# A change to a kernel

A Trainium2 kernel in raw Bass. Each change is traced through the code before it is run; then its result is given, and at the end why.

## The inputs

The reference program's inputs, by name, type and shape:

~~~text
x: float32 [16, 100, 256]
ctx_768: float32 [16, 361, 192]
mask_BxS2_bf1: bool [16, 361]
L0_attn_Wqkv: float32 [768, 256]
L0_attn_bqkv: float32 [768]
L0_attn_Wr: float32 [257, 16]
L0_attn_br: float32 [257]
L0_xattn_W_Q: float32 [256, 256]
L0_xattn_W_K: float32 [192, 256]
L0_xattn_W_V: float32 [192, 256]
L0_xattn_W_O: float32 [256, 256]
L0_xattn_ln_lat_g: float32 [256]
L0_xattn_ln_lat_b: float32 [256]
L0_xattn_ln_in_g: float32 [192]
L0_xattn_ln_in_b: float32 [192]
L0_ffn_U1: float32 [256, 64]
L0_ffn_V1: float32 [64, 1024]
L0_ffn_b1: float32 [1024]
L0_ffn_U2: float32 [1024, 64]
L0_ffn_V2: float32 [64, 256]
L0_ffn_b2: float32 [256]
L1_attn_qkv_w: float32 [768, 256]
L1_attn_qkv_b: float32 [768]
L1_attn_out_w: float32 [256, 256]
L1_attn_out_b: float32 [256]
L1_xattn_Wq: float32 [256, 256]
L1_xattn_Wk: float32 [192, 256]
L1_xattn_Wv: float32 [192, 256]
L1_xattn_Wo: float32 [256, 256]
L1_ffn_router_w: float32 [8, 256]
L1_ffn_router_b: float32 [8]
L1_ffn_w_up: float32 [8, 512, 256]
L1_ffn_w_down: float32 [8, 256, 512]
L1_ffn_shared_w_up: float32 [1, 512, 256]
L1_ffn_shared_w_down: float32 [1, 256, 512]
~~~

## The kernel

This version passes the check below. Parts that the changes do not touch are left out, as marked.

~~~python
from contextlib import ExitStack
import concourse.bass as bass
from concourse import mybir
from concourse.alu_op_type import AluOpType as ALU
ACT = mybir.ActivationFunctionType
AX = mybir.AxisListType.X
F32, BF16, U8 = mybir.dt.float32, mybir.dt.bfloat16, mybir.dt.uint8
F32R = mybir.dt.float32r
B, T, D = 16, 100, 256
S, DC = 361, 192
G = 4
GT = G * T
C = D // 128
CK = DC // 2
JT = [(0, 128), (128, 128), (256, S - 256)]
FF, RANK = 1024, 64
E, F = 8, 512
NE = E + 1
FC = F // 128
NR = 257
# ... lines 21 to 24 left out
PIECES = [0, 0, 1, 0, 2, 1]
WPIECES = [0, 1, 0, 2, 0, 1]
NSTACK = 16 * len(PIECES)
WSLOTS = 3
LAG = 3
# ... lines 30 to 39 stand in the diff
def nth(ring, phase, i):
    before = 0
    for name, uses in USES[ring].items():
        if name == phase:
            assert i < uses, (ring, phase, i)
            return before + i + 1
        before += uses
    raise KeyError(phase)
# ... lines 48 to 76 left out
class Self:
    heads, scale, hgs, keys, tiles, lead = 16, 0.25, 4, T, [(0, T)], 2
    def __init__(self, phase, relative, steps, last, then):
        self.p, self.relative, self.steps, self.last, self.then = phase, relative, steps, last, then
class Cross:
    keys, tiles, relative, last = S, JT, False, {}
    def __init__(self, phase, pre, heads, scale, masked, lead, steps):
        self.p, self.pre, self.heads, self.scale, self.masked = phase, pre, heads, scale, masked
        self.hgs, self.lead, self.steps = heads // 4, lead, steps
CROSS1 = Cross("C1", "P1", 8, float(32 ** -0.5), False, 1, C1_STEPS)
CROSS4 = Cross("C4", "P4", 16, 0.25, True, 2, C4_STEPS)
SELF0, SELF3 = Self("S0", True, S0_STEPS, S0_LAST, CROSS1), Self("S3", False, S3_STEPS, S3_LAST, CROSS4)
# ... lines 89 to 105 left out
def decoder(nc, a, out):
    with ExitStack() as ctx:
        def sb(name, shape, dt=F32):
            return ctx.enter_context(nc.sbuf_tensor(name, shape, dt))
# ... lines 110 to 113 left out
        def sem(name):
            return ctx.enter_context(nc.semaphore(name))
# ... lines 116 to 126 left out
        u2, v2 = sb("u2", [128, FF // 128, 128]), sb("v2", [128, D])
        b1c, one64 = sb("b1c", [128, FF // 128]), sb("one64", [128, 1])
        rw, rb = sb("rw", [128, C, E]), sb("rb", [T, E])
        rank8 = sb("rank8", [T, E])
        sele = sb("sele", [128, E, 128])
        ident = sb("ident", [128, 128])
        identb = sb("identb", [128, 128], BF16)
        mask16, mask32 = sb("mask16", [128, 8]), sb("mask32", [128, 4])
        negones = sb("negones", [T, 128], BF16)
        ones32 = sb("ones32", [128, 32])
        neghalf = sb("neghalf", [128, 4])
        alibi = sb("alibi", [T, 16, T], BF16)
# ... lines 139 to 154 left out
        oT = sb("oT", [128, 4, T])
        rec = sb("rec", [T, 16])
        o = sb("o", [T, D])
        onT = sb("onT", [128, C, T])
        y = sb("y", [T, 2, D])
        bn6 = sb("bn6", [128, 4, 6])
        mv = sb("mv", [128, 4, 3, 2])
        vare = sb("vare", [128, 4, 3])
        rstd = sb("rstd", [128, 4, 3])
        UNION = 51200
        union, union_r = sb_both("union", [128, UNION // 4])
# ... lines 166 to 183 left out
        vx = region(8672, 128, [2, 3, 512], F32)
        cT = region(20960, CK, [2, 2, S], F32)
        cx = region(26736, 128, [2, 3, DC], F32)
# ... lines 187 to 190 left out
        qtok = region(1600, 128, [GT], F32)
# ... lines 192 to 202 left out
        qp_dram = nc.dram_tensor("q_pieces", (3, D, GT), BF16).ap()
        banks = {r: [ctx.enter_context(nc.psum_tensor(f"{r}_{i}", [128, 512], F32)) for i in range(n)]
                 for r, n in DEPTH.items()}
        def bank(ring, n):
            return banks[ring][(n - 1) % DEPTH[ring]]
# ... lines 208 to 213 stand in the diff
            group_sems.append(s)
            return s
# ... lines 216 to 222 stand in the diff
        half_in = [gsem(f"half_in{i}") for i in range(2 * WSLOTS)]
        down_used = gsem("down_used")
        half_hi, half_lo = gsem("half_hi"), gsem("half_lo")
        x_hi, x_lo = gsem("x_hi"), gsem("x_lo")
        hid_hi_made = gsem("hid_hi_made")
        hid_lo_made = gsem("hid_lo_made")
        pieces_made = gsem("pieces_made")
        kTb_made = gsem("kTb_made")
        qbdb_made = gsem("qbdb_made")
        qbd_made = gsem("qbd_made")
        dshift_made = gsem("dshift_made")
        var_made = gsem("var_made")
        rstd_made = gsem("rstd_made")
        ln_done = gsem("ln_done")
        z_made = gsem("z_made")
        cz_made = gsem("cz_made")
        bias_made = gsem("bias_made")
# ... lines 240 to 254 stand in the diff
        s0_fills = [("content", 0), ("content", 1), ("content", 2), ("rows", 0), ("rows", 1)]
        for u in range(4 * G):
            s0_fills += [("content", u + 3)] if u + 3 < 4 * G else []
            s0_fills += [("rows", u + 2)] if u + 2 < 4 * G else []
        def pa_content(b, hg):
            return nth("pa", "S0", 7 + s0_fills.index(("content", 4 * b + hg)))
# ... lines 261 to 269 left out
        def wait_half_used(engine, k):
# ... lines 271 to 273 left out
            else:
                engine.wait_ge(full["pb"], nth("pb", "M5", e * FC + FC - 1))
        def half_parts(k):
            return wh_slots[k // 2 % WSLOTS][:, k % 2, :], experts_r[:, k // 2 % WSLOTS, k % 2 * 1024:(k % 2 + 1) * 1024]
        def kv_fill(L, b, ring, i):
            per = USES[ring][L.pre]
            if b == 0:
                return nth(ring, L.pre, i)
            return nth(ring, L.p, (2 if ring == "pk0" else 0) + (b - 1) * per + i)
# ... lines 283 to 298 stand in the diff
                for t, n in ((u1, "u1"), (v1, "v1"), (u2, "u2"), (v2, "v2"), (b1c, "b1c")):
                    act.dma_start(t[:], a[n]).then_inc(w_ffn, 16)
                act.dma_start(wqkv[3][:], a["wqkv3"]).then_inc(w_self3, 16)
                act.dma_start(bqk[3][:], a["bqk3"]).then_inc(w_self3, 16)
# ... lines 303 to 308 stand in the diff
                act.dma_start(colmask[0:S - 256, 2, :], a["maskT"][256:S, :]).then_inc(w_cross4, 16)
                act.dma_start(rowmask[:], a["mask"].rearrange("b s -> (b s)").partition_broadcast(T)).then_inc(w_cross4, 16)
# ... lines 311 to 314 left out
            def _(dve):
                nc.vector.memset(negones[:], -1.0).then_inc(made, 1)
                nc.vector.memset(ones32[:], 1.0).then_inc(made, 1)
# ... lines 318 to 324 stand in the diff
                pick = union[0:R, 300:303]
                hb = union[0:R, 400:400 + 130].bitcast(BF16)[:, 0:NR]
                mb = union[0:R, 600:600 + 130].bitcast(BF16)[:, 0:NR]
                lb = union[0:R, 800:800 + 130].bitcast(BF16)[:, 0:NR]
                r = union[0:R, 1000:1000 + NR]
# ... lines 330 to 340 left out
                nc.vector.tensor_scalar(r, hb, pick[:, 0:1], None, ALU.mult).then_inc(made, 1)
                dve.wait_ge(made, 12)
                nc.vector.scalar_tensor_tensor(out=r2, in0=mb, scalar=pick[:, 1:2], in1=r, op0=ALU.mult, op1=ALU.add).then_inc(made, 1)
                dve.wait_ge(made, 13)
                nc.vector.scalar_tensor_tensor(out=wstack[:], in0=lb, scalar=pick[:, 2:3], in1=r2, op0=ALU.mult, op1=ALU.add).then_inc(made, 1)
                dve.wait_ge(made, 14)
        with nc.Fori(0, B // G, 1) as g:
# ... lines 348 to 354 stand in the diff
                    sync.dma_start(qp_dram.rearrange("s (c p) t -> p s c t", p=128), pieces[:]).then_inc(pieces_out, 16)
                    sync.wait_ge(pieces_out, 16)
                    for s, piece in enumerate(PIECES):
                        sync.dma_start(qstack[16 * s:16 * s + 16], qp_dram[piece].rearrange("(h d) t -> d h t", d=16)).then_inc(qstack_in, 16)
                    for b in range(G):
                        if b < 2:
                            sync.wait_ge(full["pa"], nth("pa", "S0", 6))
                        else:
                            sync.wait_ge(full["pk1"], kv_fill(CROSS1, b - 2, "pk1", 0))
                            sync.wait_ge(full["pk0"], kv_fill(CROSS1, b - 2, "pk0", 0))
# ... lines 365 to 370 stand in the diff
                        src = a["ctxT"][bass.ds(g * G + b, 1)].rearrange("a d s -> (a d) s")
                        sync.dma_start(cT[:, b % 2, :, :], src.rearrange("(k p) s -> p k s", p=CK)).then_inc(cT_in[b % 2], 16)
                    for k in range(2 * WSLOTS, 2 * NE):
                        wait_half_used(sync, k - 2 * WSLOTS)
                        sync.dma_start(half(k), a["experts"][k // 2][:, k % 2 * 1024:(k % 2 + 1) * 1024]).then_inc(half_in[k % (2 * WSLOTS)], 16)
# ... lines 376 to 382 stand in the diff
                    def claim(ring, n):
                        if n > DEPTH[ring]:
                            pe.wait_ge(done[ring], n - DEPTH[ring])
                        return bank(ring, n)
                    def transpose_x(ph, src, ready, counts):
                        for b in range(G):
                            pe.wait_ge(ready, counts[b])
                            for c, ring in enumerate(("pk0", "pk1")):
                                n = nth(ring, ph, 0)
                                p = claim(ring, n) if b == 0 else bank(ring, n)
                                last = nc.tensor.transpose(p[:, b * T:(b + 1) * T], src[:, b, c * 128:(c + 1) * 128], ident[0:T, 0:T])
                                if b == G - 1:
                                    last.then_inc(full[ring], 1)
                    def wait_xT(ph):
                        pe.wait_ge(done["pk0"], nth("pk0", ph, 0))
                        pe.wait_ge(done["pk1"], nth("pk1", ph, 0))
# ... lines 399 to 411 left out
                    def positions():
                        pe.wait_ge(qstack_in, 16 * len(PIECES))
                        pe.wait_ge(pool_step, 1)
                        for k in range(13):
                            ring = "pa" if k % 2 == 0 else "pb"
# ... lines 417 to 448 left out
                    def values(L, b, i):
                        wv_l = wv[1] if L is CROSS1 else wv[4]
                        n = kv_fill(L, b, "pk1", (1 if L is CROSS1 else 0) + i)
                        p = claim("pk1", n)
                        j0, J = JT[i]
                        for k in range(2):
                            last = mm(p[0:J, 0:D], cT[:, b % 2, k, j0:j0 + J], wv_l[:, k, :], start=(k == 0), stop=(k == 1))
                        last.then_inc(full["pk1"], 1)
                    def content(b, hg):
                        pe.wait_ge(qbd_made, QBD["S0"] + b + 1)
                        mm(claim("pa", pa_content(b, hg))[0:T, 0:4 * T], kT[:, hg // 2, b * T:(b + 1) * T], qbd[:, b % 2, hg * 4 * T:(hg + 1) * 4 * T],
                           start=True, stop=True).then_inc(full["pa"], 1)
                    def rows(L, b, hg):
                        s = b % 2
                        if L.relative:
                            pe.wait_ge(done["pa"], pa_content(b, hg))
                            p = claim("pa", pa_max(L, b, hg))
                            for h in range(4):
                                last = nc.tensor.transpose(p[0:T, h * T:(h + 1) * T], s0[:, s, 4 * hg + h, :], ident[0:T, 0:T])
# ... lines 468 to 474 stand in the diff
                            h = 4 * hg + u
                            last = mm(p[:, u * T:(u + 1) * T], qbdb[:, s, h * T:h * T + 128], kTb[:, h // 8, b * T:(b + 1) * T],
                                      start=False, stop=True, skip_group_check=True)
# ... lines 478 to 484 stand in the diff
                        s, d = b % 2, hg_of(L, b, hg)
                        if not L.relative:
                            pe.wait_ge(qbd_made, QBD[L.p] + b + 1)
                        j0, J = L.tiles[j]
                        p = claim("pb", pb_exp(L, b, hg, j))[0:J, 0:4 * T]
# ... lines 490 to 499 left out
                        mm(p, negones[:, 0:J], dshift[:, d % 4, :], start=False, stop=True).then_inc(full["pb"], 1)
# ... lines 501 to 528 left out
                    def epilogue(L, li, b, part):
                        per = 1 if L.relative else 3
# ... lines 531 to 567 left out
                    def attention(L, li):
# ... lines 569 to 586 left out
                        times_v(L, G - 1, L.hgs - 1)
                        for part in range(3):
# ... lines 589 to 599 stand in the diff
                    pe.wait_ge(w_cross1, 96)
                    attention(SELF0, 0)
                    transpose_x("X1", z, z_made, [b + 1 for b in range(G)])
                    wait_xT("X1")
# ... lines 604 to 610 left out
                    pe.wait_ge(done["pk0"], nth("pk0", "F2", 0))
                    NF = FF // 128
                    n_po = nth("po", "F2", 0)
                    for i in range(NF + LAG):
                        if i < NF:
                            n = nth("pb", "F2", i)
                            mm(claim("pb", n)[:, 0:GT], v1[:, i * 128:(i + 1) * 128], ptok, start=True, stop=True).then_inc(full["pb"], 1)
                        if i >= LAG:
                            f = i - LAG
                            if f == 0:
                                claim("po", n_po)
                            pe.wait_ge(done["pb"], nth("pb", "F2", f))
                            last = mm(bank("po", 1)[:, 0:GT], u2[:, f, :], hid[:, f, :], start=(f == 0), stop=(f == NF - 1))
# ... lines 624 to 632 stand in the diff
                    attention(SELF3, 3)
                    transpose_x("X4", x, ln_done, [LN["S3"] + b + 1 for b in range(G)])
                    wait_xT("X4")
                    for i in range(C):
                        project_T("pk0", nth("pk0", "C4", i), wq[4], 128 * i)
# ... lines 638 to 650 left out
                    for i in range(chunks + LAG):
# ... lines 652 to 661 left out
                        if i >= LAG:
# ... lines 663 to 669 left out
                            for k, (w, hs) in enumerate(steps):
                                for c in range(C):
                                    last = mm(yb[c][:, 0:GT], w[:, c * 128:(c + 1) * 128], hs, start=(u == 0 and k == 0), stop=(u == chunks - 1 and k == 2))
                                    if u == chunks - 1 and k == 2:
                                        last.then_inc(full["pa"], 1)
                            if f == FC - 1 and e + WSLOTS < NE:
                                last.then_inc(down_used, 1)
                        if i == FC:
# ... lines 678 to 682 left out
                            pe.wait_ge(done["pk0"], nth("pk0", "M5", 0))
                        if i % FC == 0 and 0 < i < chunks:
# ... lines 685 to 688 left out
                                pe.wait_ge(done["pk1"], nth("pk1", "X5", 0))
                            mm(bank("pk1", 1)[:, 0:GT], sele[:, e, :], ctop, start=True, stop=True).then_inc(full["pk1"], 1)
# ... lines 691 to 700 stand in the diff
                    def copy_xT(ph):
                        n = nth("pk0", ph, 0)
                        act.wait_ge(full["pk0"], n)
                        fn(xT[:, 0, :], bank("pk0", n)[:, 0:GT], ACT.Copy).then_inc(done["pk0"], 1)
                    def project_q(L):
                        for c in range(C):
                            n = nth("pk0", L.p, c)
                            act.wait_ge(full["pk0"], n)
                            fn(qT[:, c, :], bank("pk0", n)[:, 0:GT], ACT.Copy).then_inc(done["pk0"], 1)
                    def self_project(li, L):
                        for i in range(4):
                            n = nth("pk0", L.p, i)
                            act.wait_ge(full["pk0"], n)
                            dst = (qT if i < C else kT)[:, i % C, :]
                            fn(dst, bank("pk0", n)[:, 0:GT], ACT.Identity, bias=bqk[li][:, i:i + 1]).then_inc(done["pk0"], 1)
# ... lines 716 to 725 left out
                    def attention(L):
                        for u in range(G * L.hgs):
# ... lines 728 to 731 left out
                            for j, (j0, J) in enumerate(L.tiles):
                                n = pb_exp(L, b, hg, j)
                                act.wait_ge(full["pb"], n)
                                src, dst = bank("pb", n)[0:J, 0:4 * T], pT[0:J, d % 3, j, :]
# ... lines 736 to 758 left out
                    for k in range(1, 13, 2):
                        n = nth("pb", "S0", k // 2)
                        act.wait_ge(full["pb"], n)
                        fn(pos[:, :, 8 * k:8 * k + 8], bank("pb", n)[0:T, :].rearrange("p (i m) -> p m i", i=8), ACT.Copy).then_inc(done["pb"], 1)
# ... lines 763 to 766 left out
                    fn(xT[:, 0, :], bank("pk0", n)[:, 0:GT], ACT.Identity, bias=lat_gb[:, 2:3], scale=lat_gb[:, 0:1]).then_inc(done["pk0"], 1)
# ... lines 768 to 773 left out
                    fn(ptok, bank("pk0", n)[:, 0:GT], ACT.Copy).then_inc(done["pk0"], 1)
                    for i in range(FF // 128):
                        n = nth("pb", "F2", i)
                        act.wait_ge(full["pb"], n)
                        fn(hid[:, i, :], bank("pb", n)[:, 0:GT], ACT.Gelu_apprx_tanh, bias=b1c[:, i:i + 1]).then_inc(done["pb"], 1)
# ... lines 779 to 785 stand in the diff
                    project_q(CROSS4)
                    attention(CROSS4)
# ... lines 788 to 792 left out
                    for i in range(NE * FC + 1):
                        if i < NE * FC:
                            if i == FC + 1:
                                n = nth("pk0", "M5", 0)
                                act.wait_ge(full["pk0"], n)
                                fn(ctop[0:E, :], bank("pk0", n)[0:E, 0:GT], ACT.Copy).then_inc(done["pk0"], 1)
                            n = nth("pb", "M5", i)
                            act.wait_ge(full["pb"], n)
                            fn(hid[:, i % 4, :], bank("pb", n)[:, 0:GT], ACT.Silu).then_inc(done["pb"], 1)
# ... lines 802 to 812 left out
                def _(pool):
                    steps = [0]
                    def block_diagonal(L, b):
                        per = L.heads // C
                        m = mask16 if per == 8 else mask32
                        for c in range(C):
                            dst = qbd[:, b % 2, c * per * T:(c + 1) * per * T].rearrange("p (h t) -> p h t", h=per)
                            q = qT[:, c, b * T:(b + 1) * T].unsqueeze(1).broadcast_to([128, per, T])
                            ins = nc.gpsimd.tensor_tensor(dst, q, m[:].unsqueeze(2).broadcast_to([128, per, T]), ALU.mult)
                        ins.then_inc(qbd_made, 1)
                    def diagonal_shifts(L, b, hg):
# ... lines 824 to 828 left out
                        dst = dshift[:, d % 4, :].rearrange("p (h t) -> p h t", h=4)
# ... lines 830 to 837 left out
                    def inverse_std(what, b):
                        r = ASK[(what, b)]
                        P, n = (128, 3) if what == "cx" else (T, 1)
                        pool.wait_ge(var_made, r + 1)
                        nc.gpsimd.tensor_scalar(vare[0:P, r % 4, 0:n], mv[0:P, r % 4, 0:n, 1], EPS, None, ALU.add).then_inc(pool_step, 1)
                        steps[0] += 1
                        pool.wait_ge(pool_step, steps[0])
                        nc.gpsimd.tensor_tensor(rstd[0:P, r % 4, 0:n], vare[0:P, r % 4, 0:n], neghalf[0:P, 0:n], ALU.pow).then_inc(rstd_made, 1)
                    def attention(L):
                        ph = L.p
                        pool.wait_ge(done["pk0"], nth("pk0", ph, C - 1))
                        block_diagonal(L, 0)
                        for hg in range(L.lead):
                            diagonal_shifts(L, 0, hg)
                        if L.relative:
# ... lines 853 to 858 stand in the diff
                                inverse_std(ph, b - 1)
                            if u + L.lead < G * L.hgs:
                                diagonal_shifts(L, (u + L.lead) // L.hgs, (u + L.lead) % L.hgs)
                            if L is CROSS1 and hg == 0 and b + 2 < G:
                                inverse_std("cx", b + 2)
                            if L is CROSS1 and b > 0 and hg == L.hgs - 1:
                                inverse_std(ph, b - 1)
                            if L.relative and hg == 0 and b + 2 < G:
                                pool.wait_ge(full["pa"], pa_content(b, 3))
# ... lines 868 to 872 left out
                        if L is not SELF0:
                            inverse_std(ph, G - 1)
# ... lines 875 to 885 stand in the diff
                    attention(CROSS4)
# ... lines 887 to 892 left out
                def _(dve):
                    v = nc.vector
                    steps = [0]
                    def then(ins):
                        ins.then_inc(dve_step, 1)
                        steps[0] += 1
                        dve.wait_ge(dve_step, steps[0])
                    def copy_xT(ph):
                        n = nth("pk1", ph, 0)
                        dve.wait_ge(full["pk1"], n)
                        v.tensor_copy(xT[:, 1, :], bank("pk1", n)[:, 0:GT]).then_inc(done["pk1"], 1)
                    def moments(src, what, b):
                        r = ASK[(what, b)]
                        then(v.bn_stats(bn6[0:T, r % 4, :], src))
                        v.bn_aggr(mv[0:T, r % 4, 0, :], bn6[0:T, r % 4, :]).then_inc(var_made, 1)
                    def normalised(dst, src, what, b, signal):
# ... lines 909 to 921 stand in the diff
                            dve.wait_ge(full["pk1"], n)
                            v.tensor_tensor(v16[:, b, :, 0:16], bank("pk1", n)[0:T, 0:D].rearrange("p (h d) -> p h d", h=16),
                                            bv[li][:].rearrange("p (h d) -> p h d", h=16), ALU.add).then_inc(done["pk1"], 1)
                    def context_stats(b):
                        s, r = b % 2, ASK[("cx", b)]
                        dve.wait_ge(cx_in[s], 32 * (b // 2 + 1))
                        for j, (j0, J) in enumerate(JT):
                            then(v.bn_stats(bn6[0:J, j, :], cx[0:J, s, j, :]))
                        for j, (j0, J) in enumerate(JT):
                            ins = v.bn_aggr(mv[0:J, r % 4, j, :], bn6[0:J, j, :])
                            if j < 2:
                                then(ins)
                        ins.then_inc(var_made, 1)
                    def context_normalised(b):
                        s, r = b % 2, ASK[("cx", b)]
                        dve.wait_ge(rstd_made, r + 1)
                        for j, (j0, J) in enumerate(JT):
                            ins = v.tensor_scalar(cx[0:J, s, j, :], cx[0:J, s, j, :], mv[0:J, r % 4, j, 0:1], rstd[0:J, r % 4, j:j + 1], ALU.subtract, ALU.mult)
                            if j < 2:
                                then(ins)
                        ins.then_inc(cz_made, 1)
                    def turned(L, b):
                        n = kv_fill(L, b, "pk1", 0)
                        dve.wait_ge(full["pk1"], n)
                        v.tensor_scalar(cT[:, b % 2, 1, :], bank("pk1", n)[0:CK, 0:S], in_gb[:, 1:2], in_gb[:, 3:4], ALU.mult, ALU.add).then_inc(done["pk1"], 1)
                    def values(L, b, i):
                        s, (j0, J) = b % 2, JT[i]
                        n = kv_fill(L, b, "pk1", (1 if L is CROSS1 else 0) + i)
                        dve.wait_ge(full["pk1"], n)
                        src = bank("pk1", n)[0:J, 0:D]
# ... lines 952 to 957 stand in the diff
                        dve.wait_ge(done["pk0"], kv_fill(L, b, "pk0", USES["pk0"][L.pre] - 1))
                        v.tensor_copy(kxTb[:, b % 2, :, 0:S], kxT[:, b % 2, :, :]).then_inc(kTb_made, 1)
                    def mask_bias(b, batch):
                        row = rowmask[:, bass.ds(batch * S, S)]
                        v.tensor_scalar(rowbias[:, b % 2, :], row, 1.0, BIG, ALU.subtract, ALU.mult).then_inc(bias_made, 1)
                        for P, j0, j1 in ((128, 0, 2), (S - 256, 2, 3)):
                            col = colmask[0:P, j0:j1, bass.ds(batch, 1)].rearrange("p j a -> p (j a)")
                            v.tensor_scalar(colbias[0:P, b % 2, j0:j1], col, 1.0, BIG * CROSS4.scale, ALU.subtract, ALU.mult).then_inc(bias_made, 1)
# ... lines 966 to 978 stand in the diff
                        v.scalar_tensor_tensor(
                            out=s0[:, b % 2, 4 * hg:4 * hg + 4, :], in0=bank("pa", n)[0:T, 0:4 * T].rearrange("p (h t) -> p h t", h=4), scalar=SELF0.scale,
                            in1=pos.rearrange("p (h b) t -> p h b t", b=G)[:, 4 * hg:4 * hg + 4, b, :],
                            op0=ALU.mult, op1=ALU.add).then_inc(done["pa"], 1)
                    def wait_shift(L, b):
                        if b > 1:
                            dve.wait_ge(dshift_made, hg_of(L, b - 2, L.hgs - 1) + 1)
                    def row_maxima(L, b, hg):
# ... lines 987 to 989 left out
                        dve.wait_ge(full["pa"], n)
                        v.tensor_reduce(shift[:, b % 2, 4 * hg:4 * hg + 4], bank("pa", n)[0:T, 0:4 * T].rearrange("p (h t) -> p h t", h=4), AX, ALU.max).then_inc(done["pa"], 1)
                    def head_maxima(L, b, h):
# ... lines 993 to 998 left out
                        src, dst = bank("pa", n)[0:T, 0:S], shift[:, b % 2, h:h + 1]
                        if L.masked:
                            v.tensor_tensor_reduce(masked[:, h % 2, :], src, rowbias[:, b % 2, :], 1.0, -3.4e38, ALU.add, ALU.max, dst).then_inc(done["pa"], 1)
                        else:
                            v.tensor_reduce(dst, src, AX, ALU.max).then_inc(done["pa"], 1)
                    def epilogue(L, b, part):
                        per = 1 if L.relative else 3
                        if part == 0:
# ... lines 1007 to 1009 left out
                            H = L.heads
                            if L is CROSS1:
                                sums = p.rearrange("p (i r) -> p i r", r=32)[:, 8:16, 0]
                                heads = p[:, 0:D].rearrange("p (h d) -> p h d", h=H)
                            else:
                                sums = p.rearrange("p (i r) -> p i r", r=32)[:, :, 16]
                                heads = p.rearrange("p (i r) -> p i r", r=32)[:, :, 0:16]
                            then(v.reciprocal(rec[:, 0:H], sums))
# ... lines 1018 to 1024 stand in the diff
                        elif part == 1:
                            n = nth("ps", L.p, per * b + 1)
                            dve.wait_ge(full["ps"], n)
                            v.tensor_copy(onT[:].rearrange("p c t -> p (c t)"), bank("ps", n)[:, 0:C * T]).then_inc(done["ps"], 1)
# ... lines 1029 to 1064 left out
                    def attention(L):
# ... lines 1066 to 1078 left out
                        for u in range(G * L.hgs):
                            b, hg = divmod(u, L.hgs)
                            if L is SELF0 and b >= 2 and hg == 0:
                                context_stats(b - 2)
# ... lines 1083 to 1095 stand in the diff
                            normalised(z[:, 3, :], x[:, 3, :], "z", 3, z_made)
                            return
# ... lines 1098 to 1103 stand in the diff
                        n = nth("pk1", "S0", b)
                        dve.wait_ge(full["pk1"], n)
                        v.tensor_tensor(v16[:, b, :, 0:16], bank("pk1", n)[0:T, 0:D].rearrange("p (h d) -> p h d", h=16),
                                        bv[0][:].rearrange("p (h d) -> p h d", h=16), ALU.add).then_inc(done["pk1"], 1)
                        if b == 1:
                            dve.wait_ge(done["pk0"], nth("pk0", "S0", C - 1))
# ... lines 1110 to 1114 left out
                    for k in range(0, 13, 2):
                        n = nth("pa", "S0", k // 2)
                        w = min(8, T - 8 * k)
                        dve.wait_ge(full["pa"], n)
                        v.tensor_copy(pos[:, :, 8 * k:8 * k + w], bank("pa", n)[0:T, 0:64 * w].rearrange("p (i m) -> p m i", i=w)).then_inc(done["pa"], 1)
                    dve.wait_ge(done["pa"], nth("pa", "S0", 6))
                    dve.wait_ge(done["pb"], nth("pb", "S0", 5))
                    dve.wait_ge(w_cross1, 96)
                    attention(SELF0)
                    n = nth("pk1", "X1", 0)
                    dve.wait_ge(full["pk1"], n)
# ... lines 1126 to 1143 stand in the diff
                    copy_xT("X4")
                    attention(CROSS4)
# ... lines 1146 to 1148 left out
                    dve.wait_ge(pv_done, hg_of(CROSS4, G - 1, 3) + 1)
# ... lines 1150 to 1158 left out
                    v.tensor_tensor(c[0], bank("ps", n)[0:T, 0:G * E].rearrange("p (b e) -> p b e", b=G),
                                    rb[:].unsqueeze(1).broadcast_to([T, G, E]), ALU.add).then_inc(done["ps"], 1)
# ... lines 1161 to 1180 left out
                    v.tensor_tensor(c[11], c[7], over_e(top[:, 24:28]), ALU.mult).then_inc(comb_made, 1)
                    for i in range(NE * FC + 1):
                        if FC <= i < NE * FC:
                            e = i // FC - 1
                            if i % FC == 0:
                                dve.wait_ge(full["pk1"], nth("pk1", "M5", e))
                            dve.wait_ge(done["pb"], nth("pb", "M5", i))
                            v.tensor_tensor(hid[:, i % 4, :], hid[:, i % 4, :], bank("pk1", 1)[:, 0:GT], ALU.mult).then_inc(gated, 1)
# ... lines 1189 to 1191 left out
                            v.tensor_tensor(hid_lo[:, (i - 1) % 4, :], h, hid_hi[:, (i - 1) % 4, :].bitcast(F32), ALU.subtract).then_inc(hid_lo_made, 1)
                    for i in range(C):
# ... lines 1194 to 1209 stand in the diff
    import concourse.bacc as bacc
    from concourse.bass_utils import run_bass_kernel_spmd
# ... lines 1212 to 1255 left out
    a["rank8"] = np.tile(np.arange(E, 0, -1, dtype=f32), (T, 1))
# ... lines 1257 to 1276 left out
~~~

## The check

Each version is built for the chip and then run in the instruction-level simulator with its race detector on. The run must end, and the outputs must be finite and agree with the reference within bounds. A version can fail by a data race, a semaphore race, a deadlock, NaN or inf, wrong values, a read of memory that it has not written, or a refusal by the build. The simulator fills memory that was never written with NaN and refuses most reads of bytes that still belong to an earlier tile.

## Change 1, to the kernel above

~~~diff
--- before.py
+++ after.py
@@ -30,10 +30,10 @@
 USES = {
     "pk0": dict(X0=1, S0=4, P1=3, X1=1, C1=2 + 9, X2=1, F2=1, X3=1, S3=4, P4=2, X4=1, C4=2 + 6, X5=1, M5=1),
     "pk1": dict(X0=1, S0=4, P1=4, X1=1, C1=12, X2=1, X3=1, S3=4, P4=3, X4=1, C4=9, X5=1, M5=E),
-    "pa": dict(S0=7 + 32, C1=32, S3=16, C4=64, M5=2),
+    "pa": dict(S0=7 + 32, C1=32, F2=4, S3=16, C4=64, M5=2 + 4),
     "pb": dict(S0=6 + 16, C1=24, F2=8, S3=16, C4=48, M5=NE * FC),
     "po": dict(S0=4, C1=4, F2=1, S3=4, C4=4),
-    "ps": dict(S0=4, C1=12, F2=4, S3=12, C4=12, M5=5),
+    "ps": dict(S0=4, C1=12, S3=12, C4=12, M5=1),
     "pv": dict(S0=16, C1=8, S3=16, C4=16),
 }
 DEPTH = {"pa": 2, "pb": 2, "pk0": 1, "pk1": 1, "po": 1, "ps": 1}
@@ -208,6 +208,7 @@
         w_const, w_self0, w_cross1 = sem("w_const"), sem("w_self0"), sem("w_cross1")
         w_ffn, w_self3, w_cross4, w_router = sem("w_ffn"), sem("w_self3"), sem("w_cross4"), sem("w_router")
         made = sem("made")
+        x_in, y_out = sem("x_in"), sem("y_out")
         group_sems = []
         def gsem(name):
             s = sem(name)
@@ -216,7 +217,6 @@
         full = {r: gsem(f"{r}_full") for r in DEPTH}
         done = {r: gsem(f"{r}_done") for r in DEPTH}
         pv_done = gsem("pv_done")
-        x_in, y_out = gsem("x_in"), gsem("y_out")
         cx_in = [gsem("cx_in0"), gsem("cx_in1")]
         cT_in = [gsem("cT_in0"), gsem("cT_in1")]
         pieces_out, qstack_in = gsem("pieces_out"), gsem("qstack_in")
@@ -240,15 +240,16 @@
         gated = gsem("gated")
         logit_made, exp_made = gsem("logit_made"), gsem("exp_made")
         comb_made = gsem("comb_made")
+        vx_ones = gsem("vx_ones")
         dve_step, pool_step = gsem("dve_step"), gsem("pool_step")
         LN = {"S0": 0, "C1": 4, "F2": 8, "S3": 12, "C4": 16, "M5": 20}
-        asked = [("S0", 0), ("cx", 0), ("S0", 1), ("cx", 1), ("S0", 2), ("z", 0), ("z", 1), ("z", 2), ("S0", 3), ("z", 3)]
+        asked = [("S0", 0), ("z", 0), ("cx", 0), ("S0", 1), ("z", 1), ("cx", 1), ("S0", 2), ("z", 2), ("S0", 3), ("z", 3)]
         asked += [("cx", 2), ("cx", 3)] + [("C1", b) for b in range(G)]
         for ph in ("F2", "S3", "C4", "M5"):
             asked += [(ph, b) for b in range(G)]
         ASK = {k: i for i, k in enumerate(asked)}
         QBD = {"S0": 0, "C1": 4, "S3": 8, "C4": 12}
-        QBDB = {"C1": 0, "S3": 4, "C4": 8}
+        QBDB = {"C1": 0, "S3": 8, "C4": 16}
         KTB = {"C1": 0, "S3": 4, "C4": 5}
         def hg_of(L, b, hg):
             return {"S0": 0, "C1": 16, "S3": 24, "C4": 40}[L.p] + b * L.hgs + hg
@@ -283,16 +284,18 @@
         with nc.Block() as block:
             @block.sync
             def _(sync):
-                for t, n in ((ident, "ident"), (mask16, "mask16"), (mask32, "mask32"), (one64, "one64"),
-                             (neghalf, "neghalf"), (rank8, "rank8"), (alibi, "alibi")):
-                    sync.dma_start(t[:], a[n]).then_inc(w_const, 16)
-                sync.dma_start(union[0:NSTACK + 3, 0:NR], a["wr_stack"]).then_inc(w_const, 16)
-                sync.dma_start(union[0:NSTACK + 3, 300:303], a["w_pick"]).then_inc(w_const, 16)
+                sync.dma_start(z[:], a["x"][0:G].rearrange("b t d -> t b d")).then_inc(x_in, 16)
+                sync.dma_start(ident[:], a["ident"]).then_inc(w_const, 16)
                 sync.dma_start(wqkv[0][:], a["wqkv0"]).then_inc(w_self0, 16)
                 sync.dma_start(bqk[0][:], a["bqk0"]).then_inc(w_self0, 16)
                 sync.dma_start(bv[0][:], a["bv0"].partition_broadcast(T)).then_inc(w_self0, 16)
+                sync.dma_start(union[0:NSTACK + 3, 0:NR], a["wr_stack"]).then_inc(w_const, 16)
+                sync.dma_start(union[0:NSTACK + 3, 300:303], a["w_pick"]).then_inc(w_const, 16)
+                for t, n in ((mask16, "mask16"), (mask32, "mask32"), (one64, "one64"), (neghalf, "neghalf"), (rank8, "rank8")):
+                    sync.dma_start(t[:], a[n]).then_inc(w_const, 16)
             @block.scalar
             def _(act):
+                act.wait_ge(w_self0, 48)
                 for t, n in ((wq[1], "wq1"), (wk[1], "wk1"), (wv[1], "wv1"), (wo[1], "wo1"),
                              (lat_gb, "lat_gb"), (in_gb, "in_gb")):
                     act.dma_start(t[:], a[n]).then_inc(w_cross1, 16)
@@ -303,6 +306,7 @@
                 act.dma_start(bv[3][:], a["bv3"].partition_broadcast(T)).then_inc(w_self3, 16)
                 act.dma_start(bo3[:], a["bo3"].partition_broadcast(T)).then_inc(w_self3, 16)
                 act.dma_start(wo[3][:], a["wo3"]).then_inc(w_self3, 16)
+                act.dma_start(alibi[:], a["alibi"]).then_inc(w_self3, 16)
                 for t, n in ((wq[4], "wq4"), (wk[4], "wk4"), (wv[4], "wv4"), (wo[4], "wo4")):
                     act.dma_start(t[:], a[n]).then_inc(w_cross4, 16)
                 act.dma_start(colmask[:, 0:2, :], a["maskT"][0:256, :].rearrange("(j p) b -> p j b", p=128)).then_inc(w_cross4, 16)
@@ -318,7 +322,7 @@
                 nc.vector.memset(v16[:], 1.0).then_inc(made, 1)
                 nc.vector.memset(qbdb[:], 0.0).then_inc(made, 1)
                 nc.vector.memset(mv[:], 1.0).then_inc(made, 1)
-                dve.wait_ge(w_const, 144)
+                dve.wait_ge(w_const, 128)
                 nc.vector.tensor_copy(identb[:], ident[:]).then_inc(made, 1)
                 R = NSTACK + 3
                 w = union[0:R, 0:NR]
@@ -348,7 +352,6 @@
             with nc.Block() as block:
                 @block.sync
                 def _(sync):
-                    sync.dma_start(x[:], a["x"][bass.ds(g * G, G)].rearrange("b t d -> t b d")).then_inc(x_in, 16)
                     for k in range(2 * WSLOTS):
                         sync.dma_start(half(k), a["experts"][k // 2][:, k % 2 * 1024:(k % 2 + 1) * 1024]).then_inc(half_in[k], 16)
                     sync.wait_ge(pieces_made, 1)
@@ -365,6 +368,9 @@
                         src = a["ctx"][bass.ds(g * G + b, 1)].rearrange("a s d -> (a s) d")
                         sync.dma_start(cx[:, b % 2, 0:2, :], src[0:256, :].rearrange("(j p) d -> p j d", p=128)).then_inc(cx_in[b % 2], 16)
                         sync.dma_start(cx[0:S - 256, b % 2, 2, :], src[256:S, :]).then_inc(cx_in[b % 2], 16)
+                    sync.wait_ge(full["pk0"], nth("pk0", "X1", 0))
+                    sync.wait_ge(full["pk1"], nth("pk1", "X1", 0))
+                    sync.dma_start(z[:], a["x"][bass.ds((g + 1) % (B // G) * G, G)].rearrange("b t d -> t b d")).then_inc(x_in, 16)
                     for b in range(G):
                         L, u = (CROSS1, b + 2) if b < 2 else (CROSS4, b - 2)
                         sync.wait_ge(full["pk1"], kv_fill(L, u, "pk1", USES["pk1"][L.pre] - 1))
@@ -376,7 +382,6 @@
                     for b in range(G):
                         sync.wait_ge(ln_done, LN["M5"] + b + 1)
                         sync.dma_start(out[bass.ds(g * G + b, 1)].rearrange("a t d -> (a t) d"), x[:, b, :]).then_inc(y_out, 16)
-                    sync.wait_ge(y_out, 16 * G)
                 @block.tensor
                 def _(pe):
                     mm = nc.tensor.matmul
@@ -468,7 +473,7 @@
                             last.then_inc(full["pa"], 1)
                             return
                         pe.wait_ge(kTb_made, KTB[L.p] + 1)
-                        pe.wait_ge(qbdb_made, QBDB[L.p] + b + 1)
+                        pe.wait_ge(qbdb_made, QBDB[L.p] + 2 * b + hg // 2 + 1)
                         p = claim("pa", pa_max(L, b, hg))
                         mm(p[:, 0:4 * T], identb[0:T, :], alibi[:, 4 * hg:4 * hg + 4, :].rearrange("p h t -> p (h t)"), start=True, stop=True)
                         for u in range(4):
@@ -478,7 +483,7 @@
                         last.then_inc(full["pa"], 1)
                     def head(L, b, h):
                         pe.wait_ge(kTb_made, KTB[L.p] + b + 1)
-                        pe.wait_ge(qbdb_made, QBDB[L.p] + b + 1)
+                        pe.wait_ge(qbdb_made, QBDB[L.p] + 2 * b + h // (L.heads // C) + 1)
                         mm(claim("pa", pa_max(L, b, h))[:, 0:S], qbdb[:, b % 2, h * T:h * T + 128], kxTb[:, b % 2, h // (L.heads // C), 0:S],
                            start=True, stop=True).then_inc(full["pa"], 1)
                     def exp_scores(L, b, hg, j):
@@ -589,11 +594,10 @@
                             epilogue(L, li, G - 1, part)
                     def three_products(parts):
                         return [(0, parts[0]), (1, parts[0]), (0, parts[1])]
-                    pe.wait_ge(w_const, 144)
+                    pe.wait_ge(w_const, 128)
                     pe.wait_ge(w_self0, 48)
                     pe.wait_ge(made, 14)
-                    pe.wait_ge(x_in, 16)
-                    transpose_x("X0", x, x_in, [16] * G)
+                    transpose_x("X0", z, x_in, [(g + 1) * 16] * G)
                     wait_xT("X0")
                     self_project(0, SELF0)
                     positions()
@@ -624,9 +628,9 @@
                     last.then_inc(full["po"], 1)
                     pe.wait_ge(done["po"], n_po)
                     for b in range(G):
-                        p = claim("ps", nth("ps", "F2", b))
-                        mm(p[0:T, 0:D], qtok[:, b * T:(b + 1) * T], v2[:], start=True, stop=True).then_inc(full["ps"], 1)
-                    pe.wait_ge(w_self3, 80)
+                        p = claim("pa", nth("pa", "F2", b))
+                        mm(p[0:T, 0:D], qtok[:, b * T:(b + 1) * T], v2[:], start=True, stop=True).then_inc(full["pa"], 1)
+                    pe.wait_ge(w_self3, 96)
                     transpose_x("X3", x, ln_done, [LN["F2"] + b + 1 for b in range(G)])
                     wait_xT("X3")
                     self_project(3, SELF3)
@@ -691,10 +695,10 @@
                     for i in range(C):
                         pe.wait_ge(done["pa"], nth("pa", "M5", i))
                     for b in range(G):
-                        p = claim("ps", nth("ps", "M5", 1 + b))
+                        p = claim("pa", nth("pa", "M5", C + b))
                         for c in range(C):
                             last = nc.tensor.transpose(p[0:T, c * 128:(c + 1) * 128], yT[:, c, b * T:(b + 1) * T], ident[:, :])
-                        last.then_inc(full["ps"], 1)
+                        last.then_inc(full["pa"], 1)
                 @block.scalar
                 def _(act):
                     fn = nc.scalar.activation
@@ -779,7 +783,7 @@
                     act.wait_ge(full["po"], 1)
                     fn(qtok, bank("po", 1)[:, 0:GT], ACT.Identity, bias=one64[:]).then_inc(done["po"], 1)
                     copy_xT("X3")
-                    act.wait_ge(w_self3, 80)
+                    act.wait_ge(w_self3, 96)
                     self_project(3, SELF3)
                     attention(SELF3)
                     copy_xT("X4")
@@ -853,6 +857,8 @@
                             block_diagonal(L, 1)
                         for u in range(G * L.hgs):
                             b, hg = divmod(u, L.hgs)
+                            if L is SELF0 and hg == 0 and b >= 2:
+                                inverse_std("z", b - 2)
                             if L is SELF0 and hg == 1 and b >= 2:
                                 inverse_std("cx", b - 2)
                             if L.hgs == 4 and b > 0 and hg == L.hgs - 1:
@@ -875,11 +881,13 @@
                     pool.memset(qstack[NSTACK:NSTACK + 3], 1.0).then_inc(pool_step, 1)
                     steps[0] += 1
                     pool.wait_ge(pool_step, 1)
-                    pool.wait_ge(w_const, 144)
+                    pool.wait_ge(w_const, 128)
                     attention(SELF0)
-                    for what, b in (("z", 0), ("z", 1), ("z", 2), ("S0", 3), ("z", 3)):
+                    for what, b in (("z", 2), ("S0", 3), ("z", 3)):
                         inverse_std(what, b)
                     attention(CROSS1)
+                    pool.wait_ge(pv_done, hg_of(CROSS1, G - 1, 1) + 1)
+                    pool.memset(vx[:], 1.0).then_inc(vx_ones, 1)
                     for b in range(G):
                         inverse_std("F2", b)
                     attention(SELF3)
@@ -909,13 +917,22 @@
                         r = ASK[(what, b)]
                         dve.wait_ge(rstd_made, r + 1)
                         v.tensor_scalar(dst, src, mv[0:T, r % 4, 0, 0:1], rstd[0:T, r % 4, 0:1], ALU.subtract, ALU.mult).then_inc(signal, 1)
-                    def add_x(src, b, ring_n=None):
-                        ins = v.tensor_tensor(y[:, b % 2, :], src, x[:, b, :], ALU.add)
+                    def add_x(src, b, ring_n=None, ring="ps", residual=None):
+                        ins = v.tensor_tensor(y[:, b % 2, :], src, (x if residual is None else residual)[:, b, :], ALU.add)
                         if ring_n is None:
                             then(ins)
                         else:
-                            ins.then_inc(done["ps"], 1)
-                            dve.wait_ge(done["ps"], ring_n)
+                            ins.then_inc(done[ring], 1)
+                            dve.wait_ge(done[ring], ring_n)
+                    def sums_and_norms(ph, first):
+                        for b in range(G + 1):
+                            if b < G:
+                                n = nth("pa", ph, first + b)
+                                dve.wait_ge(full["pa"], n)
+                                add_x(bank("pa", n)[0:T, 0:D], b, n, "pa")
+                                moments(y[:, b % 2, :], ph, b)
+                            if b > 0:
+                                normalised(x[:, b - 1, :], y[:, (b - 1) % 2, :], ph, b - 1, ln_done)
                     def self_values(li, L):
                         for b in range(G):
                             n = nth("pk1", L.p, b)
@@ -952,6 +969,7 @@
                         if L is CROSS1:
                             ins = v.tensor_copy(vx[0:J, s, i, 0:D], src)
                         else:
+                            dve.wait_ge(vx_ones, 1)
                             ins = v.tensor_copy(vx[0:J, s, i, :].rearrange("p (h d) -> p h d", h=16)[:, :, 0:16], src.rearrange("p (h d) -> p h d", h=16))
                         ins.then_inc(done["pk1"], 1)
                     def keys_bf16(L, b):
@@ -966,13 +984,12 @@
                     def q_bf16(L, b):
                         per = L.heads // C
                         m = mask16 if per == 8 else mask32
-                        if b == 0:
-                            dve.wait_ge(done["pk0"], nth("pk0", L.p, C - 1))
                         for c in range(C):
+                            if b == 0:
+                                dve.wait_ge(done["pk0"], nth("pk0", L.p, c))
                             dst = qbdb[:, b % 2, c * per * T:(c + 1) * per * T].rearrange("p (h t) -> p h t", h=per)
                             q = qT[:, c, b * T:(b + 1) * T].unsqueeze(1).broadcast_to([128, per, T])
-                            ins = v.tensor_tensor(dst, q, m[:].unsqueeze(2).broadcast_to([128, per, T]), ALU.mult)
-                        ins.then_inc(qbdb_made, 1)
+                            v.tensor_tensor(dst, q, m[:].unsqueeze(2).broadcast_to([128, per, T]), ALU.mult).then_inc(qbdb_made, 1)
                     def content(b, hg):
                         n = pa_content(b, hg)
                         dve.wait_ge(full["pa"], n)
@@ -1018,7 +1035,7 @@
                             v.tensor_tensor(o[:].rearrange("p (h d) -> p h d", h=H), heads, rec[:, 0:H].unsqueeze(2).broadcast_to([T, H, D // H]), ALU.mult).then_inc(done["ps"], 1)
                             if L.relative:
                                 dve.wait_ge(done["ps"], n)
-                                add_x(o[:], b)
+                                add_x(o[:], b, residual=z)
                                 moments(y[:, b % 2, :], L.p, b)
                         elif L.relative:
                             return
@@ -1083,13 +1100,14 @@
                             for slot in range(len(L.tiles) + 1):
                                 steps_beside(L, b, hg, slot)
                             if L is SELF0 and b >= 2 and hg == 1:
+                                normalised(z[:, b - 2, :], x[:, b - 2, :], "z", b - 2, z_made)
                                 context_normalised(b - 2)
+                            if L is SELF0 and b >= 1 and hg == 3:
+                                dve.wait_ge(ln_done, b)
+                                moments(x[:, b - 1, :], "z", b - 1)
                         if L is SELF0:
-                            for b in range(3):
-                                moments(x[:, b, :], "z", b)
                             epilogue(L, G - 1, 0)
-                            for b in range(3):
-                                normalised(z[:, b, :], x[:, b, :], "z", b, z_made)
+                            normalised(z[:, 2, :], x[:, 2, :], "z", 2, z_made)
                             normalised(x[:, 3, :], y[:, 1, :], "S0", 3, ln_done)
                             dve.wait_ge(ln_done, LN["C1"])
                             moments(x[:, 3, :], "z", 3)
@@ -1098,6 +1116,8 @@
                         for part in range(3):
                             epilogue(L, G - 1, part)
                         normalised(x[:, G - 1, :], y[:, (G - 1) % 2, :], L.p, G - 1, ln_done)
+                    dve.wait_ge(x_in, (g + 1) * 16)
+                    dve.wait_ge(y_out, g * (16 * G))
                     copy_xT("X0")
                     dve.wait_ge(w_self0, 48)
                     for b in range(G):
@@ -1126,18 +1146,12 @@
                     v.tensor_scalar(xT[:, 1, :], bank("pk1", n)[:, 0:GT], lat_gb[:, 1:2], lat_gb[:, 3:4], ALU.mult, ALU.add).then_inc(done["pk1"], 1)
                     attention(CROSS1)
                     copy_xT("X2")
-                    for b in range(G):
-                        n = nth("ps", "F2", b)
-                        dve.wait_ge(full["ps"], n)
-                        add_x(bank("ps", n)[0:T, 0:D], b, n)
-                        moments(y[:, b % 2, :], "F2", b)
-                        normalised(x[:, b, :], y[:, b % 2, :], "F2", b, ln_done)
+                    sums_and_norms("F2", 0)
                     copy_xT("X3")
-                    dve.wait_ge(w_self3, 80)
+                    dve.wait_ge(w_self3, 96)
                     self_values(3, SELF3)
                     dve.wait_ge(done["pk0"], nth("pk0", "S3", 3))
                     v.tensor_copy(kTb[:], kT[:]).then_inc(kTb_made, 1)
-                    then(v.memset(vx[:, :, :, :], 1.0))
                     attention(SELF3)
                     dve.wait_ge(w_cross4, 112)
                     mask_bias(0, g * G)
@@ -1194,16 +1208,13 @@
                         n = nth("pa", "M5", i)
                         dve.wait_ge(full["pa"], n)
                         v.tensor_copy(yT[:, i, :], bank("pa", n)[:, 0:GT]).then_inc(done["pa"], 1)
-                    for b in range(G):
-                        n = nth("ps", "M5", 1 + b)
-                        dve.wait_ge(full["ps"], n)
-                        add_x(bank("ps", n)[0:T, 0:D], b, n)
-                        moments(y[:, b % 2, :], "M5", b)
-                        normalised(x[:, b, :], y[:, b % 2, :], "M5", b, ln_done)
+                    sums_and_norms("M5", C)
             nums = [s.num for s in group_sems]
             assert max(nums) - min(nums) == len(nums) - 1
             nc.gpsimd.sem_clear(range(min(nums), max(nums) + 1))
             nc.all_engine_barrier()
+        nc.sync.wait_ge(y_out, 16 * B)
+        nc.sync.wait_ge(x_in, 16 * (B // G + 1))
 def kernel(**inputs):
     import numpy as np
     import ml_dtypes
~~~

### Trace

1. Hunks in order.
- USES: F2's four token sums and M5's four final transposes move from ring ps (1 bank) to pa (2 banks).
- x_in and y_out become plain semaphores, outside the per-group clear. vx_ones is added. `asked` is reordered. QBDB becomes 0/8/16.
- Setup: z is loaded from a["x"], alibi moves to w_self3, w_const goes from 144 to 128, and ACT waits on w_self0.
- Sync: z for the next group is fetched after X1, and the closing y_out wait is dropped.
- PE: `rows` and `head` wait on qbdb_made per chunk. X0 reads z. F2 and M5 claim pa.
- Pool: inverse_std("z") moves earlier, and `pool.memset(vx[:], 1.0)` is added.
- DVE: add_x takes a ring and a residual, sums_and_norms is new, q_bf16 increments per chunk, z moments move into the loop, and x_in/y_out waits open the group.
- End: final waits on y_out and x_in.

2. Counts. w_const has ident, wr_stack, w_pick and five tables, 8 DMAs = 128. w_self3 was 80, plus alibi = 96, and all three waits changed. In `rows`, alibi is read only past the `L.relative` return, so in S3, after PE's wait for 96. Closed.

3. x_in. Setup gives 16 and each of the four groups adds 16. Group 0 waits for 16, group 3 for 64, and the end for 80 = 16*(4+1). Can the prefetch overwrite z too early? It waits for full pk0 and pk1 of X1. Those transposes follow all four z_made, and each z_made follows the DVE residual add of its batch. In-flight increments survive `sem_clear`, since x_in is outside group_sems. The names were allocated before the first gsem, so the contiguity assertion holds on the printed lines. The wrap at g=3 reads x[0:4], which is in bounds.

4. y_out. Group g's DVE waits for 64g before any write to x. At g=1 that is all four stores of group 0. No later store is issued until DVE has moved on, so no other increment can meet it. The end waits for 256 = 4*64. Closed by `dve.wait_ge(y_out, g * (16 * G))`.

5. Ring pa. Uses are 39, 32, 4, 16, 64, 6. F2 takes 72..75. Its claim of 72 waits for done 70, the next-to-last C1 maximum. M5 takes 156, 157 for y and 158..161 for transposes, and 158 waits for 156. DVE's `sums_and_norms("M5", C)` uses indices 2..5. PSUM reads stay on DVE. The last use of y[0] before add_x(2) is normalised(0), just before it on the same engine. On stale data, the Trainium skill's VectorE page warns only about reading a fresh write. This is a write after a read, so it is no certain fault.

6. Order of `asked`. DVE: S0_0; z0 at the end of (1,3); cx0 at (2,0); S0_1; z1 at (2,3); cx1 at (3,0); S0_2; z2 at (3,3); S0_3; z3. Pool: S0_0 at (1,3), z0 at (2,0), cx0 at (2,1), S0_1 at (2,3), z1, cx1, S0_2, then z2, S0_3, z3. Both equal the list.
Does `dve.wait_ge(ln_done, b)` block DVE on itself? The old code took moments of x[2] straight after the loop, so normalised("S0",2) lies inside the loop. The same position for b=0 is by (1,3). The exact line is left out, but this supports the wait. Pool at u=8 waits for the end of DVE's u=7, while shifts through unit 9 are already issued, so PE can move.

7. mv slots, r%4. Slot 0: S0_0, z1, S0_3. Slot 1: z0 (normalised at (2,1)), cx1 (stats at (3,0)), z3. Slot 2: cx0, S0_2. Slot 3: S0_1, z2. Each is consumed before its rewrite.

8. vx memset on Pool. It waits for pv_done 24, past the last C1 product (16+6+1+1). DVE's C4 values wait for vx_ones. vx covers bytes 8672..20960 of the union. Whether hid or another F2 tile lies there is in left-out lines, so nothing is concluded.

9. q_bf16. It now signals after chunk 0 and again after chunk 1. Chunk c writes columns c*per*T to (c+1)*per*T. For S3 per=8: chunk 0 writes 0..799 and chunk 1 writes 800..1599. QBDB totals are 4*2=8 per phase, so 0/8/16 fits.
What do the readers touch? `qbdb[:, s, h*T:h*T + 128]` is 128 columns wide, although a head has T=100. Head 7 reads 700..827. Columns 800..827 belong to chunk 1.
Head 7 is in rows(b, hg=1), whose wait is QBDB + 2b + 1//2 + 1 = 8+0+0+1 = 9 for b=0. That is met by chunk 0 alone. Previously the single increment followed both chunks.

10. Is the overlap ordered otherwise? In C1, head 3 reads 300..427 and chunk 1 starts at 400. Its claim waits for done pa of head 1, a DVE maximum that cannot fall between the two chunk instructions of q_bf16. That maximum follows chunk 1 in the in-order queue, so C1 is covered. In C4, head 7 claims after head 5's maximum, so it is covered too.
In S3, b=0, rows(0,1) is pa use 77 (39+32+4+2), so its claim waits for done 75, the last F2 sum. That precedes q_bf16(0). rows(0,0) claims against 74. kTb_made 5 comes from the kTb copy before attention(SELF3), also before q_bf16.
No printed wait in `rows` covers chunk 1. With lead=2, rows(0,0) and rows(0,1) are naturally both issued ahead of any product; the head of PE's attention is left out.

11. Timing. When kTb_made rises, all of qT and kT are projected, so chunk 1 follows chunk 0 at once. It streams 800 elements per partition, near 0.8 µs or more at 0.96 GHz. PE needs two 400-column alibi products and seven short products before head 7, which is of the same order. Output rows 100..127 from those extra columns are unused, so values would survive. The read of 800..827 against DVE's write remains unordered.

12. Weighing. The semaphore totals, statistics order, z prefetch and ring move hold on the printed lines. The same-engine reuse of y and the unseen union layout are lesser risks. The first fault expected is in S3 of group 0: PE's 128-wide read of head 7 meets DVE's chunk-1 write of qbdb, and only chunk 0's increment is awaited. The forecast is a data race.

Verdict before the run: it fails with a data race (chance of passing: 13 in 100).

### Result

The version failed with a data race.

~~~text
RaceCondition: Single-core race (core 0)
WRITE(bn6) without proper synchronization with prior op READ(bn6) which is DVE instruction #86, but this WRITE is only synchronized with DVE instructions through #85.
Prior Instruction I-4446 : DVE BNStatsAggregate wait:S[dve_step]>=19 out=[dt.float32@mv_set:[[24, 100], [1, 2]]] in=[dt.float32@bn6_set:[[24, 100], [1, 6]]]  update:S[var_made]++1
Current Instruction I-4448 : DVE BNStats wait:S[cx_in1]>=32 out=[dt.float32@bn6_set:[[24, 128], [1, 6]]] in=[dt.float32@union_set+7260:[[12800, 128], [1, 192]]]  update:S[dve_step]++1
~~~

## Why change 1 failed

Another version passed the same check. Against the failing version (the hunks that bear on the fault; one other is left out):

~~~diff
--- before.py
+++ after.py
@@ -157,7 +157,7 @@
         o = sb("o", [T, D])
         onT = sb("onT", [128, C, T])
         y = sb("y", [T, 2, D])
-        bn6 = sb("bn6", [128, 4, 6])
+        bn6, bn6_cx = sb("bn6", [128, 4, 6]), sb("bn6_cx", [128, 3, 6])
         mv = sb("mv", [128, 4, 3, 2])
         vare = sb("vare", [128, 4, 3])
         rstd = sb("rstd", [128, 4, 3])
@@ -459,6 +459,8 @@
                         for k in range(2):
                             last = mm(p[0:J, 0:D], cT[:, b % 2, k, j0:j0 + J], wv_l[:, k, :], start=(k == 0), stop=(k == 1))
                         last.then_inc(full["pk1"], 1)
+                    def q_chunks(L, h):
+                        return min(C, (h + 1) // (L.heads // C) + 1)
                     def content(b, hg):
                         pe.wait_ge(qbd_made, QBD["S0"] + b + 1)
                         mm(claim("pa", pa_content(b, hg))[0:T, 0:4 * T], kT[:, hg // 2, b * T:(b + 1) * T], qbd[:, b % 2, hg * 4 * T:(hg + 1) * 4 * T],
@@ -473,7 +475,7 @@
                             last.then_inc(full["pa"], 1)
                             return
                         pe.wait_ge(kTb_made, KTB[L.p] + 1)
-                        pe.wait_ge(qbdb_made, QBDB[L.p] + 2 * b + hg // 2 + 1)
+                        pe.wait_ge(qbdb_made, QBDB[L.p] + 2 * b + q_chunks(L, 4 * hg + 3))
                         p = claim("pa", pa_max(L, b, hg))
                         mm(p[:, 0:4 * T], identb[0:T, :], alibi[:, 4 * hg:4 * hg + 4, :].rearrange("p h t -> p (h t)"), start=True, stop=True)
                         for u in range(4):
@@ -928,6 +930,8 @@
                         for b in range(G + 1):
                             if b < G:
                                 n = nth("pa", ph, first + b)
+                                if b > 1:
+                                    dve.wait_ge(ln_done, LN[ph] + b - 1)
                                 dve.wait_ge(full["pa"], n)
                                 add_x(bank("pa", n)[0:T, 0:D], b, n, "pa")
                                 moments(y[:, b % 2, :], ph, b)
@@ -943,9 +947,9 @@
                         s, r = b % 2, ASK[("cx", b)]
                         dve.wait_ge(cx_in[s], 32 * (b // 2 + 1))
                         for j, (j0, J) in enumerate(JT):
-                            then(v.bn_stats(bn6[0:J, j, :], cx[0:J, s, j, :]))
+                            then(v.bn_stats(bn6_cx[0:J, j, :], cx[0:J, s, j, :]))
                         for j, (j0, J) in enumerate(JT):
-                            ins = v.bn_aggr(mv[0:J, r % 4, j, :], bn6[0:J, j, :])
+                            ins = v.bn_aggr(mv[0:J, r % 4, j, :], bn6_cx[0:J, j, :])
                             if j < 2:
                                 then(ins)
                         ins.then_inc(var_made, 1)
~~~

The message names `bn_aggr(mv[0:T, r % 4, 0, :], bn6[0:T, r % 4, :])` and then the first `bn_stats(bn6[0:J, j, :], cx[0:J, s, j, :])` of `context_stats(1)` (wait `cx_in1` >= 32).

In `asked`, ("z", 1) has index 4, so r % 4 = 0. `moments(x[:, 1, :], "z", 1)` now runs at b = 2, hg = 3. `context_stats(1)` follows at b = 3, hg = 0 and writes `bn6` slot j = 0. The aggregate increments only `var_made`; DVE waits on nothing that implies it. It is synchronized through #85, and the aggregate is #86. The rule, from the message: between two DVE compute instructions, a write needs synchronization with an earlier read even on the same engine.

The ("z", 0) aggregate reads slot 1. The `then` after the j = 0 write stands before the j = 1 write, so that pair likely passes.

Before the change the z moments came after the loop. S0's aggregates reached DVE through Pool's `rstd_made`, awaited in `normalised`.

`bn6_cx` removes the shared bytes, a cure. The VectorE page shows stale reads after writes with no wait, but does not settle a write after a read, so harm on a chip is unclear.

The trace in hindsight. The cause forecast was not the one reported. Step 12 decided it: "The first fault expected is in S3 of group 0" is false, since the race came in SELF0, between `moments` and `context_stats` on `bn6` slot 0. Step 7 followed only `mv` slots and left out `bn6`, which `context_stats` indexes by j.

Step 5, "it is no certain fault", is false under the message's rule: `add_x` for b = 2 writes y[0] after `normalised(0)` reads it, and `full["pa"]` does not cover that read. The passing version waits for `ln_done`. Not run as a failure.

The `qbdb` overlap of steps 9 to 11 (800..827) recounts correctly. `q_chunks` removes it from the passing version; that race was not run either. Steps 6, 8 and 10 rested on left-out lines.

To carry over. When statistics calls move beside others on the same engine, follow every scratch buffer under both index rules (here r % 4 and j), and require a wait that covers the last reader before each rewrite.
